# Gated cross-attention over masked context with a ternary feed-forward block

A Trainium2 kernel in Tile, and a series of changes to it. Each change is traced through the code, then its result is given.

The kernel ranks 16 batches by how many context keys the mask keeps and, in `compact_path`, gives each ranked slot a key budget from `CAPS`; a dense path is also built, and `n_odd` counts the slots whose kept keys do not fit or that keep none. For each slot it selects and gathers the kept rows, turns them into `ctxT`, `kT` and `v`, and TensorE computes scores, transposes and weighted sums into PSUM while VectorE, ScalarE and GpSimd do the softmax and evictions. Slots above 128 keys are stored in two blocks, and odd heads read the second block first through a repeated run of columns in the mask and `kT`. The last two slots share one gather. Tile orders all engines through its dependencies, and tags with few `bufs` rotate buffers between slots.

## The inputs

The reference program's inputs, by name, type and shape:

~~~text
x: float32 [16, 224, 512]
ctx_768: float32 [16, 750, 384]
mask_BxS2_bk0: bool [16, 750]
g_xattn: float32 [1]
g_ffn: float32 [1]
L0_xattn_W_q: float32 [512, 512]
L0_xattn_W_k: float32 [384, 512]
L0_xattn_W_v: float32 [384, 512]
L0_xattn_W_o: float32 [512, 512]
L0_xattn_b_o: float32 [512]
L0_ffn_w1: float32 [2048, 512]
L0_ffn_b1: float32 [2048]
L0_ffn_w2: float32 [512, 2048]
L0_ffn_b2: float32 [512]
~~~

## The kernel

This version passes the check below. Parts that the changes do not touch are left out, as marked.

~~~python
from contextlib import ExitStack
import concourse.bass as bass
import concourse.tile as tile
from concourse import mybir
from concourse.masks import make_identity
from concourse._compat import with_exitstack
F32 = mybir.dt.float32
BF16 = mybir.dt.bfloat16
AF = mybir.ActivationFunctionType
ALU = mybir.AluOpType
AX = mybir.AxisListType
HEADS = 8
DH = 64
EPS = 1e-5
FMAX = 3.4028234663852886e38
RND = 12582912.0
GROUP = 4
CAPS = (192,) * 8 + (128,) * 6 + (64,) * 2
F16 = mybir.dt.float16
F8 = mybir.dt.float8e4
def order_batches(ctx, tc, sh, mask, x, context):
    nc = tc.nc
    P = 128
    B, J = mask.shape
    S = x.shape[1]
    NJ = 6
    TJ = J // NJ
    const = sh.const
    sel = ctx.enter_context(tc.tile_pool(name="sel", bufs=1, side="right"))
    ps = ctx.enter_context(tc.tile_pool(name="ps_sel", bufs=1, space=bass.MemoryType.PSUM))
    m8 = sel.tile([B, J], mask.dtype, name="m8")
    nc.sync.dma_start(m8, mask)
    m = sel.tile([B, J], F16, name="m")
    def numbers(tile, pattern, base, step):
        nc.gpsimd.iota(
            tile, pattern=pattern, base=base, channel_multiplier=step, allow_small_or_imprecise_dtypes=True
        )
    number = sel.tile([B, 1], F32, name="number")
    numbers(number, [[0, 1]], 0, 1)
    across = sel.tile([B, B], F32, name="across")
    numbers(across, [[1, B]], 0, 0)
    number_of = sel.tile([B, P], F16, name="number_of")
    numbers(number_of, [[0, P]], 0, 1)
    spread_no = sel.tile([P, 4, 8], F32, name="spread_no")
    start = sel.tile([P, B], F32, name="start")
    numbers(start, [[-S, B]], 0, 0)
    at = sel.tile([P, 4, 8], F32, name="at_token")
    numbers(at, [[7 * P, 4], [P, 8]], 0, 1)
    def spread(dst, src, first, second):
        by4 = src.rearrange("p (g s) -> p g s", s=4)
        first.tensor_copy(
            dst.rearrange("p g (s two) -> p g s two", two=2), by4.unsqueeze(3).to_broadcast([P, 4, 4, 2])
        )
        first.tensor_copy(dst[96:128, :, 1:2], by4[96:128, :, 1:2])
        first.tensor_copy(dst[64:128, :, 3:4], by4[64:128, :, 2:3])
        second.tensor_copy(dst[32:64, :, 5:6], by4[32:64, :, 3:4])
        second.tensor_copy(dst[64:128, :, 5:6], by4[64:128, :, 3:4])
    sh.place = const.tile([P, 192], BF16, name="place")
    sh.place_f = const.tile([P, 320], BF16, name="place_f")
    spread(spread_no, start, nc.gpsimd, nc.gpsimd)
    nc.gpsimd.tensor_tensor(at, at, spread_no, ALU.add)
    tri = sel.tile([TJ, TJ], BF16, name="tri")
# ... lines 63 to 66 left out
    sh.one = one = const.tile([TJ, TJ], BF16, name="one")
    nc.gpsimd.memset(one, 1.0)
    cap = sel.tile([1, B], F32, name="cap")
    for s in range(B):
        if s == 0 or CAPS[s] != CAPS[s - 1]:
            nc.gpsimd.memset(cap[:, s:], CAPS[s] + 0.5)
    kept = sel.tile([B, 1], F32, name="kept_of")
    nc.vector.tensor_reduce(kept, m8, AX.X, ALU.add)
# ... lines 75 to 78 left out
    key = sel.tile([B, 1], F32, name="key")
    nc.vector.scalar_tensor_tensor(key, kept, float(B), number, ALU.mult, ALU.add)
    diag = sel.tile([B, B], F32, name="diag")
    keyed = nc.vector.tensor_scalar(diag, sh.ident[:B, :B], key, None, ALU.mult).ins
    pk = ps.tile([B, B], F32, name="pk")
    nc.tensor.matmul(pk, lhsT=sh.ones[:B, :B], rhs=diag, start=True, stop=True)
    above = sel.tile([B, B], F32, name="above")
    nc.vector.tensor_scalar(above, pk, key, None, ALU.is_gt)
    rank = sel.tile([B, 1], F32, name="rank")
    nc.vector.tensor_reduce(rank, above, AX.X, ALU.add)
    perm = sel.tile([B, B], F16, name="perm")
    nc.vector.tensor_scalar(perm, across, rank, None, ALU.is_equal)
    kept_bc = sel.tile([B, P], F16, name="kept_bc")
# ... lines 92 to 94 left out
    po = ps.tile([P, 2, B], F32, name="po")
    nc.tensor.matmul(po[:, 0, :], lhsT=kept_bc, rhs=perm, start=True, stop=True)
    nc.tensor.matmul(po[:, 1, :], lhsT=number_of, rhs=perm, start=True, stop=True)
    pm = ps.tile([P, NJ, B], F32, name="pm")
    for n in range(NJ):
        nc.tensor.matmul(pm[:TJ, n, :], lhsT=m[:, n * TJ : (n + 1) * TJ], rhs=perm, start=True, stop=True)
    mT = sel.tile([TJ, NJ, B], BF16, name="mT")
    nc.scalar.copy(mT, pm[:TJ])
    pc = ps.tile([P, NJ, B], F32, name="pc")
# ... lines 104 to 106 left out
    sh.upto = const.tile([TJ, NJ, B], F32, name="upto")
    nc.scalar.copy(sh.upto, pc[:TJ])
    sh.slots = const.tile([P, 2, B], F32, name="slots")
    nc.vector.tensor_copy(sh.slots, po)
    odd = sel.tile([1, 2, B], F32, name="odd")
    nc.vector.tensor_tensor(odd[:, 0, :], sh.slots[0:1, 0, :], cap, ALU.is_gt)
    nc.vector.tensor_scalar(odd[:, 1, :], sh.slots[0:1, 0, :], 0.5, None, ALU.is_lt)
    odds = sel.tile([1, 1], F32, name="odds")
    nc.vector.tensor_reduce(odds, odd, AX.XY, ALU.add)
    n_odd = const.tile([1, 1], mybir.dt.int32, name="n_odd")
    nc.vector.tensor_copy(n_odd, odds)
    sh.first = const.tile([P, B], F32, name="first")
    nc.scalar.activation(sh.first, sh.slots[:, 1, :], AF.Copy, scale=float(J))
    where = sel.tile([P, 4, 8], F32, name="where")
    spread(where, sh.slots[:, 1, :], nc.vector, nc.gpsimd)
    sh.token = const.tile([P, 4, 8], mybir.dt.int32, name="token")
# ... lines 123 to 153 left out
):
    nc = tc.nc
    P = 128
    D = x.shape[2]
    C = context.shape[2]
    FF = w1.shape[0]
    ND, NC, NF = D // P, C // P, FF // P
    sh = Shared()
    sh.FF, sh.D = FF, D
    sh.const = const = ctx.enter_context(tc.tile_pool(name="const", bufs=1))
    sh.w1_dram, sh.w2_dram = w1, w2
    sh.ident = const.tile([P, P], F32, name="ident")
    sh.ident16 = const.tile([P, P], BF16, name="ident16")
    sh.ones = const.tile([P, P], F32, name="ones")
    sh.mhalf = const.tile([P, 2], F32, name="mhalf")
    sh.wk = const.tile([P, NC, D], F32, name="wk_sb")
    sh.wv = const.tile([P, NC, D], F32, name="wv_sb")
    sh.wq = const.tile([P, ND, D], F32, name="wq_sb")
    sh.wo = const.tile([P, ND, D], F32, name="wo_sb")
    sh.w1T = const.tile([P, ND, FF], F8, name="w1T")
    sh.w2T = const.tile([P, NF, D], F8, name="w2T")
    sh.bo = const.tile([P, D], F32, name="bo_bc")
    sh.b1 = const.tile([P, FF], F32, name="b1_bc")
    sh.b2 = const.tile([P, D], F32, name="b2_bc")
    sh.tgates = const.tile([P, 2], F32, name="tgates")
    gates = const.tile([P, 2], F32, name="gates")
# ... lines 180 to 214 left out
def ternary_weights(tc, sh, gen, evict):
    nc = tc.nc
    P = 128
    FF, D = sh.FF, sh.D
    w1, w2, w1T, w2T, ones, ident16, const = sh.w1_dram, sh.w2_dram, sh.w1T, sh.w2T, sh.ones, sh.ident16, sh.const
    inv_sw = []
    with tc.tile_pool(name="prep", bufs=2) as prep:
        NPC = 4
        W = FF * D // P // NPC
        for wi, wsrc in enumerate((w1, w2)):
            raws = []
            sums = const.tile([P, NPC], F32, name=f"wsums_{wi}")
            for k in range(NPC):
                raw = prep.tile([P, W], F32, tag="raw", name=f"raw_{wi}_{k}", bufs=6)
# ... lines 229 to 237 left out
            tot = const.tile([P, 1], F32, name=f"wtot_{wi}")
# ... lines 239 to 241 left out
            mean = const.tile([P, 1], F32, name=f"wmean_{wi}")
            nc.vector.tensor_scalar(mean, pt, 1.0 / (FF * D), 1e-5, ALU.mult, ALU.max)
            sw = const.tile([P, 1], F32, name=f"sw_{wi}")
            nc.vector.reciprocal(sw, mean)
            isw = const.tile([P, 1], F32, name=f"isw_{wi}")
            nc.vector.reciprocal(isw, sw)
            inv_sw.append(isw)
            for k in range(NPC):
# ... lines 250 to 252 left out
                wq16 = prep.tile([P, W], BF16, tag="wq16", name=f"wq16_{wi}_{k}")
                nc.scalar.activation(wq16, raw, AF.Copy, bias=-RND)
                if wi == 0:
                    for half in range(2):
                        pt = gen([P, 2, 4, P], BF16, f"w1p_{k}_{half}")
                        for dd in range(2):
                            for a in range(4):
                                at = a * D + (2 * half + dd) * P
                                nc.tensor.transpose(pt[:, dd, a, :], wq16[:, at : at + P], ident16)
                        evict(
                            w1T[:, 2 * half : 2 * half + 2, k * 4 * P : (k + 1) * 4 * P],
                            pt.rearrange("p d a f -> p d (a f)"),
                        )
                else:
                    for half in range(2):
                        pt = gen([P, 8, P], BF16, f"w2p_{k}_{half}")
                        for f in range(8):
                            at = (8 * half + f) * P
                            nc.tensor.transpose(pt[:, f, :], wq16[:, at : at + P], ident16)
                        evict(w2T[:, 8 * half : 8 * half + 8, k * P : (k + 1) * P], pt)
    return inv_sw
def dense_path(ctx, tc, sh, x, context, mask, out):
    nc = tc.nc
    P = 128
    B, S, D = x.shape
    _, J, C = context.shape
    FF = sh.FF
    NQ = 2
    TQ = S // NQ
    NJ = 6
    TJ = J // NJ
    JH = J // 2
    ND = D // P
    NC = C // P
    NF = FF // P
    NP = HEADS // 2
    NB = 512
# ... lines 290 to 293 left out
    pa = ctx.enter_context(tc.tile_pool(name="pa", bufs=1))
    ps_sim = ctx.enter_context(tc.tile_pool(name="ps_sim", bufs=2, space=bass.MemoryType.PSUM))
    ps_gen = ctx.enter_context(tc.tile_pool(name="ps_gen", bufs=3, space=bass.MemoryType.PSUM))
    ps_av = ctx.enter_context(tc.tile_pool(name="ps_av", bufs=1, space=bass.MemoryType.PSUM))
    turn = [0]
    def evict(dst, src):
        turn[0] += 1
        kind = {"saturate": False} if dst.dtype == F8 else {}
        if turn[0] % 2:
            nc.vector.tensor_copy(dst, src, **kind)
        else:
            nc.scalar.copy(dst, src, **kind)
    def gen(shape, dtype, name):
        return ps_gen.tile(shape, dtype, tag="gen", name=name)
    def load_context(b):
        ctx_sb = pa.tile([TJ, NJ, C], F32, tag="ctx", name=f"ctx_{b}")
        nc.sync.dma_start(ctx_sb, context[b].rearrange("(n p) c -> p n c", p=TJ))
        return ctx_sb
    ctx0 = load_context(0)
    live = {}
    def steps_context(b, ctx_sb=None):
        st = live.setdefault(b, {})
        def load():
            st["ctx"] = ctx_sb if ctx_sb is not None else load_context(b)
            st["ctxT"] = pa.tile([P, NC, J], F32, tag="ctxT", name=f"ctxT_{b}")
            st["kT"] = pa.tile([P, NP, J], F32, tag="kv", name=f"kT_{b}", bufs=3)
        def trans(c, h):
            pt = gen([P, JH], F32, f"ctxp_{b}_{c}_{h}")
            for n in range(3):
                nc.tensor.transpose(
                    pt[:, n * TJ : (n + 1) * TJ],
                    st["ctx"][:, 3 * h + n, c * P : (c + 1) * P],
                    ident[:TJ, :TJ],
                )
            evict(st["ctxT"][:, c, h * JH : (h + 1) * JH], pt)
        def keys(p, h):
            pk = gen([P, JH], F32, f"kp_{b}_{p}_{h}")
            for c in range(NC):
                nc.tensor.matmul(
                    pk,
                    lhsT=wk_sb[:, c, p * P : (p + 1) * P],
                    rhs=st["ctxT"][:, c, h * JH : (h + 1) * JH],
                    start=(c == 0),
                    stop=(c == NC - 1),
                )
            evict(st["kT"][:, p, h * JH : (h + 1) * JH], pk)
# ... lines 340 to 343 left out
    def values(b):
        st = live[b]
        v_sb = pa.tile([TJ, NJ, D], F32, tag="kv", name=f"v_{b}", bufs=3)
        for n in range(NJ):
            pv = gen([TJ, D], F32, f"vp_{b}_{n}")
            for c in range(NC):
                nc.tensor.matmul(
                    pv,
                    lhsT=st["ctxT"][:, c, n * TJ : (n + 1) * TJ],
                    rhs=wv_sb[:, c, :],
                    start=(c == 0),
                    stop=(c == NC - 1),
                )
            evict(v_sb[:, n, :], pv)
        st["v"] = v_sb
# ... lines 359 to 362 left out
    pb = ctx.enter_context(tc.tile_pool(name="pb", bufs=1))
    def small(name, n=1):
        return pb.tile([TQ, n], F32, tag=f"s{n}", name=name, bufs=24 if n == 1 else 4)
    def rsqrt_into(dst, src, scale):
        nc.gpsimd.tensor_scalar(dst, src, scale, EPS, ALU.mult, ALU.add)
        nc.gpsimd.tensor_tensor(dst, dst, mhalf[:TQ, 0:1], ALU.pow)
    def layernorm(dst, src, name):
        stats = small(f"bs_{name}", 6)
        nc.vector.bn_stats(stats, src)
        mv = small(f"mv_{name}", 2)
        nc.vector.bn_aggr(mv, stats)
        rstd = small(f"rs_{name}")
        rsqrt_into(rstd, mv[:, 1:2], 1.0)
        nc.vector.tensor_scalar(dst, src, mv[:, 0:1], rstd, ALU.subtract, ALU.mult)
    def row(name):
        return pb.tile([TQ, D], F32, tag="row", name=name, bufs=4)
    def steps_query(b):
        st = live.setdefault(b, {})
        def load():
            st["y"] = []
            for q in range(NQ):
                y = pb.tile([TQ, D], F32, tag="y", name=f"y_{b}_{q}", bufs=2 * GROUP + 2)
                nc.sync.dma_start(y, x[b, q * TQ : (q + 1) * TQ, :])
                st["y"].append(y)
            mb = pb.tile([TQ, J], F32, tag="mask", name=f"mask_{b}", bufs=2)
# ... lines 388 to 390 left out
            st["qT"] = pb.tile([P, NP, S], F32, tag="qT", name=f"qT_{b}", bufs=2)
            st["xn"] = []
        def norm(q):
            xn = row(f"xn_{b}_{q}")
            layernorm(xn, st["y"][q], f"x_{b}_{q}")
            st["xn"].append(xn)
        def trans(q):
            if q == 0:
                st["xnT"] = pb.tile([P, ND, S], F32, tag="xnT", name=f"xnT_{b}", bufs=1)
            pt = gen([P, ND, TQ], F32, f"xnp_{b}_{q}")
            for d in range(ND):
                nc.tensor.transpose(
                    pt[:, d, :], st["xn"][q][:, d * P : (d + 1) * P], ident[:TQ, :TQ]
                )
            evict(st["xnT"][:, :, q * TQ : (q + 1) * TQ], pt)
# ... lines 406 to 421 left out
    def scores(b, q, p):
        st = live[b]
        sims = [
            ps_sim.tile([TQ, 2, NB], F32, tag="sim", name=f"sim_{b}_{q}_{p}_{j}") for j in range(2)
# ... lines 426 to 435 left out
        if p == 0:
            st["sum", q] = pb.tile([TQ, HEADS], F32, tag="sum", name=f"sum_{b}_{q}", bufs=3)
        probs = []
        for j in range(2):
            pr = pb.tile([TQ, J], F32, tag="p", name=f"p_{b}_{q}_{p}_{j}", bufs=4)
# ... lines 441 to 457 left out
    def weighted(b, q, p, probs):
        st = live[b]
        pT = []
        for g in range(3):
# ... lines 462 to 467 left out
            t = pb.tile([TJ, 4, TQ], F32, tag="pT", name=f"pT_{b}_{q}_{p}_{g}", bufs=4)
            evict(t, pt)
            pT.append(t)
        if p == 0:
            st["av", q] = ps_av.tile([TQ, D], F32, tag="av", name=f"av_{b}_{q}")
        for j in range(2):
            h = 2 * p + j
            for n in range(NJ):
                g, i = divmod(NJ * j + n, 4)
                nc.tensor.matmul(
                    st["av", q][:, h * DH : (h + 1) * DH],
                    lhsT=pT[g][:, i, :],
                    rhs=st["v"][:, n, h * DH : (h + 1) * DH],
                    start=(n == 0),
                    stop=(n == NJ - 1),
                )
        if p == NP - 1:
            rec = pb.tile([TQ, HEADS], F32, tag="sum", name=f"rec_{b}_{q}", bufs=3)
            nc.vector.reciprocal(rec, st["sum", q])
            xo = row(f"xo_{b}_{q}")
            nc.vector.tensor_tensor(
                xo.rearrange("t (h d) -> t h d", h=HEADS),
                st["av", q].rearrange("t (h d) -> t h d", h=HEADS),
                rec.unsqueeze(2).to_broadcast([TQ, HEADS, DH]),
                ALU.mult,
            )
            st["xo", q] = xo
    def project(b, q):
# ... lines 496 to 501 left out
        xoT = pb.tile([P, ND, TQ], F32, tag="pT", name=f"xoT_{b}_{q}", bufs=4)
        evict(xoT, pt)
        po = gen([TQ, D], F32, f"op_{b}_{q}")
        for d in range(ND):
# ... lines 506 to 527 left out
    def ffn_norm(b, q):
        nm = f"{b}_{q}"
        f = {}
        xn = row(f"fx_{nm}")
        layernorm(xn, live[b]["y"][q], f"f_{nm}")
        xq = pb.tile([TQ, D], BF16, tag="xq", name=f"xq_{nm}", bufs=2)
        r, sa, f["c1"] = quant_scales(xn, small(f"ss1_{nm}"), xq, D, inv_sw[0], f"1_{nm}")
        nc.vector.tensor_scalar(xn, xn, r, sa, ALU.mult, ALU.mult)
        nc.vector.tensor_scalar(xq, xn, RND, -RND, ALU.add, ALU.add)
        f["xq"] = xq
        return f
    def ffn_up(b, q, f):
# ... lines 540 to 543 left out
        xqT = pb.tile([P, ND, TQ], BF16, tag="xqT", name=f"xqT_{nm}", bufs=2)
        evict(xqT, pt)
        h = pa.tile([TQ, FF], F32, tag="kv", name=f"h_{nm}", bufs=3)
        for g in range(FF // (2 * NB)):
            ph = ps_sim.tile([TQ, 2, NB], F32, tag="sim", name=f"hp_{nm}_{g}")
            for i in range(2):
                at = (2 * g + i) * NB
                for d in range(ND):
# ... lines 552 to 557 left out
                    )
            cols = slice(2 * g * NB, 2 * (g + 1) * NB)
            nc.vector.scalar_tensor_tensor(
                h[:, cols], ph.rearrange("t i n -> t (i n)"), f["c1"], b1_bc[:, cols], ALU.mult, ALU.add
            )
        nc.scalar.activation(h, h, AF.Gelu)
        hq = pb.tile([TQ, FF], BF16, tag="hq", name=f"hq_{nm}", bufs=2)
# ... lines 565 to 569 left out
    def ffn_down(b, q, f):
        nm = f"{b}_{q}"
        hqT = pb.tile([P, NF, TQ], BF16, tag="hqT", name=f"hqT_{nm}", bufs=1)
        for g in range(NF // 8):
            pt = gen([P, 8, TQ], BF16, f"hqp_{nm}_{g}")
            for i in range(8):
                at = (8 * g + i) * P
                nc.tensor.transpose(pt[:, i, :], f["hq"][:, at : at + P], ident16[:TQ, :TQ])
            evict(hqT[:, 8 * g : 8 * g + 8, :], pt)
        po = gen([TQ, D], F32, f"fp_{nm}")
        for k in range(NF):
# ... lines 581 to 589 left out
    NU = NQ * NP
# ... lines 591 to 626 left out
def compact_path(ctx, tc, sh, x, context, out, late_loads, stages):
    nc = tc.nc
    P = 128
    B, S, D = x.shape
    _, J, C = context.shape
    FF = sh.FF
    NQ = 2
    TQ = S // NQ
    NJ = 6
    TJ = J // NJ
    ND = D // P
    NC = C // P
    NF = FF // P
    NP = HEADS // 2
    NB = 512
    NTOK = B * S // P
    RING = 4 * S
# ... lines 644 to 647 left out
    across = ctx.enter_context(tc.tile_pool(name="across", bufs=1))
    xoT = across.tile([P, NP, RING], F32, name="xoT")
    early = xoT.rearrange("p n k -> p (n k)")
    first = ExitStack()
    pa = first.enter_context(tc.tile_pool(name="first", bufs=1, side="right"))
    ps_gen = first.enter_context(tc.tile_pool(name="ps_first", bufs=2, space=bass.MemoryType.PSUM))
    load = {"v": 0.0, "s": 0.0}
    latest = {}
    def evict(dst, src, cols):
        kind = {"saturate": False} if dst.dtype == F8 else {}
        v, s = 80 + 1.2 * cols, 90 + 1.0 * cols
        if load["v"] + v <= load["s"] + s:
            load["v"] += v
            latest["v"] = nc.vector.tensor_copy(dst, src, **kind).ins
        else:
            load["s"] += s
            latest["s"] = nc.scalar.copy(dst, src, **kind).ins
    def gen(shape, dtype, name):
        return ps_gen.tile(shape, dtype, tag="gen", name=name)
    def wide(shape, dtype, name):
        return ps_sim.tile(shape, dtype, tag="sim", name=name)
    def numbers(tile, pattern, base, step):
        nc.gpsimd.iota(
            tile, pattern=pattern, base=base, channel_multiplier=step, allow_small_or_imprecise_dtypes=True
        )
    def pow_half(dst):
        nc.gpsimd.tensor_tensor(dst, dst, sh.mhalf[:, : dst.shape[1]], ALU.pow)
    def small(name, n=2):
        return pa.tile([P, n], F32, tag=f"s{n}", name=name, bufs=24 if n == 2 else 6)
    def token(t):
        return sh.token[:, t // 7, t % 7 : t % 7 + 1]
    x_rows = x.rearrange("b s d -> (b s) d")
    out_rows = out.rearrange("b s d -> (b s) d")
    def fetch_x(dst, t):
        nc.gpsimd.indirect_dma_start(
            out=dst,
            out_offset=None,
            in_=x_rows,
            in_offset=bass.IndirectOffsetOnAxis(ap=token(t), axis=0),
            bounds_check=B * S - 1,
            oob_is_err=False,
        )
    live = [{} for _ in range(B + 1)]
    kctx = context.rearrange("b j c -> (b j) c")
    def width(s):
        return 2 * CAPS[s] if s == B - 2 else CAPS[s]
    def rows_of(s, t):
        return min(width(s) - t * P, P)
    def home(s):
        return live[min(s, B - 2)], CAPS[s] if s == B - 1 else 0
    def select(s):
        if s == B - 1:
            return
        st = live[s]
        cap = width(s)
        nt = 2 if cap > P else 1
        parts = [(s, slice(0, cap))]
        if s == B - 2:
            parts = [(s, slice(0, CAPS[s])), (s + 1, slice(CAPS[s], cap))]
        ind = pa.tile([TJ, NJ, 192], BF16, tag="ind", name=f"ind_{s}", bufs=1)
        for n in range(NJ):
            for b, at in parts:
                nc.vector.tensor_scalar(
                    ind[:, n, at], sh.place[:TJ, : at.stop - at.start], sh.upto[:, n, b : b + 1], None, ALU.is_ge
# ... lines 712 to 724 left out
        if s > 1:
            keys = pa.tile([P, 2], I32, tag="keys", name=f"keys_{s}", bufs=3)
        else:
            keys = across.tile([P, 2], I32, name=f"keys_{s}")
        for t in range(nt):
            rows = rows_of(s, t)
            for b, at in parts if len(parts) > 1 else [(s, slice(0, rows))]:
                nc.vector.tensor_scalar(
                    keys[at, t : t + 1],
                    pi[at, t : t + 1],
                    float(J - 1),
# ... lines 736 to 738 left out
                )
        st["keys"] = keys
        if s > 1:
            mb = pa.tile([TQ, 320], F32, tag="mask", name=f"mask_{s}", bufs=1)
        else:
            mb = early[:TQ, 2 * RING + 2 * s * S : 2 * RING + 2 * s * S + 320]
        if nt > 1:
            parts = [(s, slice(0, 320))]
        for b, at in parts:
            nc.vector.tensor_scalar(
                mb[:, at],
# ... lines 750 to 756 left out
    def gather(s):
        if s == B - 1:
            return
        st = live[s]
        nt = 2 if width(s) > P else 1
        if s:
            kept = pa.tile([P, 2, C], F32, tag="ctx", name=f"ctx_{s}", bufs=2)
        else:
            kept = early[:, 2 * D : 2 * D + 2 * C].rearrange("p (t c) -> p t c", t=2)
        for t in range(nt):
            rows = rows_of(s, t)
            nc.gpsimd.indirect_dma_start(
                out=kept[:rows, t, :],
                out_offset=None,
                in_=kctx,
                in_offset=bass.IndirectOffsetOnAxis(ap=st["keys"][:rows, t : t + 1], axis=0),
                bounds_check=B * J - 1,
                oob_is_err=False,
            )
        st["ctx"] = kept
    def context_pieces(s):
        if s == B - 1:
            return []
        st = live[s]
        cap = width(s)
        nt = 2 if cap > P else 1
        def trans(c0, c1):
            if c0 == 0:
                st["ctxT"] = pa.tile([P, NC, 192], F32, tag="ctxT", name=f"ctxT_{s}", bufs=1)
                st["kT"] = pa.tile([P, NP, 320], F32, tag="kT", name=f"kT_{s}", bufs=2)
                st["v"] = pa.tile([P, D], F32, tag="v", name=f"v_{s}", bufs=2)
            pt = gen([P, c1 - c0, cap], F32, f"ctxp_{s}_{c0}")
            for c in range(c0, c1):
                for t in range(nt):
# ... lines 791 to 795 left out
                    )
            evict(st["ctxT"][:, c0:c1, :cap], pt, (c1 - c0) * cap)
        def keys(p0):
            pk = gen([P, 2, cap], F32, f"kp_{s}_{p0}")
            for p in (p0, p0 + 1):
                for c in range(NC):
                    nc.tensor.matmul(
                        pk[:, p - p0, :],
                        lhsT=sh.wk[:, c, p * P : (p + 1) * P],
                        rhs=st["ctxT"][:, c, :cap],
                        start=(c == 0),
                        stop=(c == NC - 1),
                    )
            evict(st["kT"][:, p0 : p0 + 2, :cap], pk, 2 * cap)
            if cap > P:
                evict(st["kT"][DH:, p0 : p0 + 2, 192:], pk[DH:, :, :P], 2 * P)
        def values():
            w = rows_of(s, 0)
            pv = gen([P, D], F32, f"vp_{s}")
            for c in range(NC):
                nc.tensor.matmul(
                    pv[:w], lhsT=st["ctxT"][:, c, :w], rhs=sh.wv[:, c, :], start=(c == 0), stop=(c == NC - 1)
                )
            evict(st["v"][:w], pv[:w], D)
        def values_rest():
            pv = gen([P, NP, DH], F32, f"vr_{s}")
            for c in range(NC):
                by = sh.wv[:, c, :].rearrange("p (i j d) -> p i j d", j=2, d=DH)
                for j in range(2):
                    nc.tensor.matmul(
                        pv[j * DH : (j + 1) * DH],
                        lhsT=st["ctxT"][:, c, P:],
                        rhs=by[:, :, j, :],
                        start=(c == 0),
                        stop=(c == NC - 1),
                    )
            st["v_rest"] = pa.tile([P, NP, DH], F32, tag="v_rest", name=f"v_rest_{s}", bufs=2)
            evict(st["v_rest"], pv, D // 2)
        pieces = [(0.5 * nt, lambda: trans(0, 2)), (0.3 * nt, lambda: trans(2, 3))]
        pieces += [(0.01 * cap, lambda p=p: keys(p)) for p in (0, 2)]
        pieces.append((1.5, values))
        if nt > 1:
# ... lines 838 to 840 left out
    def fetch(i):
        if i:
            xp = pa.tile([P, 2, D], F32, tag="x", name=f"x_{i}", bufs=3)
        else:
            xp = early[:, : 2 * D].rearrange("p (k d) -> p k d", k=2)
        for k in range(2):
            fetch_x(xp[:, k, :], 2 * i + k)
        normed[i] = xp
    def norm(i, ks=(0, 1)):
        xp = normed[i]
        name = f"x{i}_{ks[0]}"
        part = slice(ks[0], ks[-1] + 1)
        mv = small(f"mv_{name}", 4).rearrange("p (k n) -> p k n", k=2)
        for k in ks:
# ... lines 855 to 867 left out
    def norm_first(k):
        xp = normed[0]
        st = small(f"bs_x0_{k}", 6)
        nc.vector.bn_stats(st, xp[:, k, :])
        mv = small(f"mv_x0_{k}", 4)
        nc.vector.bn_aggr(mv[:, :2], st)
        rstd = small(f"rs_x0_{k}")
        nc.vector.tensor_scalar(rstd[:, :1], mv[:, 1:2], EPS, None, ALU.add)
        power = nc.gpsimd.tensor_tensor(rstd[:, :1], rstd[:, :1], sh.mhalf[:, :1], ALU.pow)
        last = nc.vector.tensor_scalar(xp[:, k, :], xp[:, k, :], mv[:, 0:1], rstd[:, :1], ALU.subtract, ALU.mult)
        return power.ins, last.ins
    def slot_xnT(s):
        if "xnT" not in live[s]:
            live[s]["xnT"] = pa.tile([P, ND, S], F32, tag="xnT", name=f"xnT_{s}", bufs=2)
        return live[s]["xnT"]
    def turn(t):
# ... lines 884 to 887 left out
        while a < (t + 1) * P:
            s = a // S
            b = min((t + 1) * P, (s + 1) * S)
            evict(
                slot_xnT(s)[:, :, a - s * S : b - s * S],
                pt[:, :, a - t * P : b - t * P],
# ... lines 894 to 896 left out
    def query_pieces(s):
        st = live[s]
        def query(p):
            if p == 0:
                st["qT"] = pa.tile([P, NP, S], F32, tag="qT", name=f"qT_{s}", bufs=2)
            pq = gen([P, 2, S], F32, f"qp_{s}_{p}")
            for i in range(2):
                for d in range(ND):
# ... lines 905 to 910 left out
                    )
            evict(st["qT"][:, p : p + 2, :], pq, 2 * S)
        pieces = [(0.4, lambda t=t: turn(t)) for t in tiles_of(s)]
        pieces += [(3.0, lambda p=p: query(p)) for p in (0, 2)]
        return pieces
    def tiles_of(s):
        return range(-(-s * S // P), -(-(s + 1) * S // P))
    def norm_pieces(s):
        pieces = []
        for t in tiles_of(s):
            if t % 2 == 0:
                pieces.append((0.0, lambda t=t: norm(t // 2)))
                if t // 2 + 2 < NTOK // 2:
                    pieces.append((0.0, lambda t=t: fetch(t // 2 + 2)))
        return pieces
    UNITS = [(q, u) for u in range(2) for q in range(NQ)]
    def scores(s, n):
        st = live[s]
        keys, first = home(s)
        cap = CAPS[s]
        q, u = UNITS[n]
        sim = wide([TQ, 2, 2, 256], F32, f"sim_{s}_{n}")
        begin = P if cap > P else 0
        for i in range(2):
            p = 2 * u + i
            for j in range(2):
                nc.tensor.matmul(
                    sim[:, j, i, :cap],
                    lhsT=st["qT"][j * DH : (j + 1) * DH, p, q * TQ : (q + 1) * TQ],
                    rhs=keys["kT"][j * DH : (j + 1) * DH, p, first + j * begin : first + j * begin + cap],
                    start=True,
                    stop=True,
                )
        probs = pa.tile([TQ, 4, 192], F32, tag="p", name=f"p_{s}_{n}", bufs=3)
        total = small(f"sum_{s}_{n}", 4)
        for i in range(2):
            for j in range(2):
                h = 2 * i + j
                nmax = pa.tile([TQ, 1], F32, tag="nm", name=f"nm_{s}_{n}_{h}", bufs=12)
                nc.vector.tensor_tensor_reduce(
                    out=probs[:, h, :cap],
                    in0=sim[:, j, i, :cap],
                    in1=keys["mask"][:, first + j * begin : first + j * begin + cap],
                    scale=-(DH**-0.5),
                    scalar=FMAX,
                    op0=ALU.add,
# ... lines 957 to 959 left out
                nc.scalar.activation(
                    probs[:, h, :cap],
                    probs[:, h, :cap],
                    AF.Exp,
                    bias=nmax,
# ... lines 965 to 969 left out
        nc.gpsimd.tensor_tensor(
            probs[:, :, first : first + cap],
            probs[:, :, :cap],
            rec[:TQ].unsqueeze(2).to_broadcast([TQ, 4, cap]),
            ALU.mult,
        )
        load["v"] += 4 * (150 + 1.05 * cap + 83) + 150
        load["s"] += 4 * (250 + 0.96 * cap + 187)
        st["p", n] = probs
    def turn_probs(s, n):
        st = live[s]
        q, u = UNITS[n]
        cols = slice(q * TQ, (q + 1) * TQ)
        probs = st.pop(("p", n))
        if n == 0:
            st["pT"] = pa.tile([P, 12, S], F32, tag="pT", name=f"pT_{s}", bufs=1)
        w = min(CAPS[s], P)
        at = slice(home(s)[1], home(s)[1] + w)
        pt = gen([P, 4, TQ], F32, f"ptp_{s}_{n}")
        for h in range(4):
            c = CAPS[s] - w if h % 2 else 0
            nc.tensor.transpose(pt[: at.stop, h, :], probs[:, h, c : c + at.stop], ident[:TQ, :TQ])
        evict(st["pT"][at, 4 * u : 4 * u + 4, cols], pt[at], 4 * TQ)
        if CAPS[s] > P:
            pt = gen([P, 2, TQ], F32, f"ptr_{s}_{n}")
            for i in range(2):
# ... lines 996 to 998 left out
                )
            evict(st["pT"][:, 8 + 2 * u : 10 + 2 * u, cols], pt, 2 * TQ)
    def weighted(s):
        st = live[s]
        rest = CAPS[s] > P
        values, first = home(s)
        keys = slice(first, first + min(CAPS[s], P))
        av = wide([P, 2, NB], F32, f"av_{s}")
        by = av[:, :, : 2 * S].rearrange("p a (i q) -> p a i q", i=2)
        for a in range(2):
            for i in range(2):
                p = 2 * a + i
                for j in range(2):
                    rows = slice((a ^ j) * DH, ((a ^ j) + 1) * DH)
                    last = nc.tensor.matmul(
                        by[rows, a, i, :],
                        lhsT=values["v"][keys, (2 * p + j) * DH : (2 * p + j + 1) * DH],
                        rhs=st["pT"][keys, 2 * p + j, :],
                        start=(i == 0),
                        stop=(not rest and i == 1),
                    )
        if rest:
            for i in range(2):
                for a in range(2):
                    p = 2 * a + i
                    for j in range(2):
                        keys = slice(j * DH, (j + 1) * DH)
                        rows = slice((a ^ j) * DH, ((a ^ j) + 1) * DH)
                        last = nc.tensor.matmul(
                            by[rows, a, i, :],
                            lhsT=st["v_rest"][keys, p, :],
                            rhs=st["pT"][keys, 8 + p, :],
                            start=False,
                            stop=(i == 1),
# ... lines 1033 to 1035 left out
        for a in range(2):
            evict(xoT[:, 2 * a : 2 * a + 2, at : at + S], by[:, a], 2 * S)
    def attention_pieces(s):
        a = 4.0 if CAPS[s] > P else 2.6
        t = 0.8 if CAPS[s] > P else 0.5
        c = 1.4 if CAPS[s] > P else 1.0
        def both(n):
            scores(s, n)
            scores(s, n + 1)
        def wait():
            pass
# ... lines 1047 to 1054 left out
    def residual(i):
        f = pairs[i] = {}
        f["y"] = y = late["rows"].tile([P, 2, D], F32, tag="y", name=f"y_{i}", bufs=3)
        for k in range(2):
            fetch_x(y[:, k, :], 2 * i + k)
        for k in range(2):
            nc.gpsimd.tensor_tensor(y[:, k, :], y[:, k, :], sh.bo, ALU.add)
    def project(i, k):
        y = pairs[i]["y"]
        at = (2 * i + k) * P % RING
        po = gen([P, D], F32, f"op_{i}_{k}")
        for d in range(ND):
            last = nc.tensor.matmul(
                po, lhsT=xoT[:, d, at : at + P], rhs=sh.wo[:, d, :], start=(d == 0), stop=(d == ND - 1)
            )
        nc.vector.scalar_tensor_tensor(y[:, k, :], po, sh.tgates[:, 0:1], y[:, k, :], ALU.mult, ALU.add)
        load["v"] += 700
        return last.ins
    def quantiser(amax, part, least, name):
        k = small(f"k_{name}")
        nc.vector.tensor_scalar(k[:, part], amax[:, part], least, 1.0 / 127.0, ALU.max, ALU.mult)
        nc.vector.reciprocal(k[:, part], k[:, part])
        load["v"] += 300
        return k
    def unquantiser(amax, r, part, isw, name):
        c = small(f"c_{name}")
        nc.gpsimd.tensor_tensor(c[:, part], amax[:, part], r[:, part], ALU.mult)
        nc.gpsimd.tensor_scalar(c[:, part], c[:, part], 1e-5, None, ALU.max)
        latest["p"] = nc.gpsimd.tensor_scalar(c[:, part], c[:, part], isw, None, ALU.mult).ins
        return c
    def normalise(i, ks=(0, 1)):
        f = pairs[i]
        y = f["y"]
        name = f"{i}_{ks[0]}"
        part = slice(ks[0], ks[-1] + 1)
        mv = small(f"mv_y{name}", 4).rearrange("p (k n) -> p k n", k=2)
        if ks[0] == 0:
            f["fx"] = late["rows"].tile([P, 2, D], F32, tag="hq", name=f"fx_{i}", bufs=3)
            f["xq"] = pa.tile([P, 2, D], BF16, tag="xq", name=f"xq_{i}", bufs=3)
            f["xqT"] = pa.tile([P, 2 * ND, P], BF16, tag="xq", name=f"xqT_{i}", bufs=3)
# ... lines 1095 to 1119 left out
    def turn_rows(i, k):
        f = pairs[i]
        pt = gen([P, ND, P], BF16, f"xqp_{i}_{k}")
        for d in range(ND):
            nc.tensor.transpose(pt[:, d, :], f["xq"][:, k, d * P : (d + 1) * P], ident16)
        nc.scalar.copy(f["xqT"][:, k * ND : (k + 1) * ND, :], pt)
    def up(i, k, g):
        f = pairs[i]
        if g == 0:
            f["h", k] = pa.tile([P, FF], F32, tag="h", name=f"h_{i}_{k}", bufs=2)
        h = f["h", k]
        ph = wide([P, 2, NB], F32, f"hp_{i}_{k}_{g}")
        for n in range(2):
            at = (2 * g + n) * NB
            for d in range(ND):
# ... lines 1135 to 1140 left out
                )
        cols = slice(2 * g * NB, 2 * (g + 1) * NB)
        nc.vector.scalar_tensor_tensor(
            h[:, cols], ph.rearrange("t i n -> t (i n)"), f["c1", k], sh.b1[:, cols], ALU.mult, ALU.add
# ... lines 1145 to 1147 left out
    def turn_by_tensor(i, k):
        f = pairs[i]
        hq, hqT = f["hq", k], f["hqT", k]
        for g in range(2):
            pt = gen([P, NF // 2, P], BF16, f"hqp_{i}_{k}_{g}")
            for n in range(NF // 2):
                at = g * FF // 2 + n * P
                f["turned"] = nc.tensor.transpose(pt[:, n, :], hq[:, at : at + P], ident16).ins
            turned = nc.scalar.copy(hqT[:, g * NF // 2 : (g + 1) * NF // 2, :], pt)
        return turned.ins
    def gelu(i, ks=(0, 1)):
        f = pairs[i]
        name = f"{i}_{ks[0]}"
        part = slice(ks[0], ks[-1] + 1)
        ss = small(f"ss_{name}")
        amax = small(f"a2_{name}")
# ... lines 1164 to 1166 left out
        for k in ks:
            h = f["h", k]
            nc.vector.tensor_reduce(amax[:, k : k + 1], h, AX.X, ALU.max, apply_absolute_value=True)
            scale = quantiser(amax, slice(k, k + 1), 1e-5 * EPS**0.5, f"2_{i}_{k}")
            hq = late["rows"].tile([P, FF], BF16, tag="hq", name=f"hq_{i}_{k}", bufs=3)
            nc.vector.tensor_scalar(hq.bitcast(I16), h, scale[:, k : k + 1], None, ALU.mult)
            f["hqT", k] = hqT = late["rows"].tile([P, NF, P], BF16, tag="hqT", name=f"hqT_{i}_{k}", bufs=2)
# ... lines 1174 to 1190 left out
    def up_last(i, k):
        f = pairs[i]
        if k == 0:
            place = pa.tile([P, 12, S], F32, tag="pT", name="h_last", bufs=1)
# ... lines 1195 to 1198 left out
        for g in range(2):
            ph = wide([P, 2, NB], F32, f"hp_{i}_{k}_{g}")
            for n in range(2):
                at = (2 * g + n) * NB
                for d in range(ND):
# ... lines 1204 to 1209 left out
                    )
            cols = slice(2 * g * NB, 2 * (g + 1) * NB)
            nc.vector.scalar_tensor_tensor(
                h[:, cols], ph.rearrange("t i n -> t (i n)"), f["c1", k], sh.b1[:, cols], ALU.mult, ALU.add
# ... lines 1214 to 1217 left out
    def maxima(i, k):
        f = pairs[i]
        for g in range(2):
            cols = slice(2 * g * NB, 2 * (g + 1) * NB)
            nc.vector.tensor_reduce(
                f["most", k][:, g : g + 1], f["h", k][:, cols], AX.X, ALU.max, apply_absolute_value=True
            )
    def gelu_last(i, k):
        f = pairs[i]
        name = f"{i}_{k}"
        part = slice(k, k + 1)
        h = f["h", k]
        amax = small(f"a2_{name}")
        nc.vector.tensor_reduce(amax[:, part], f["most", k], AX.X, ALU.max)
        scale = quantiser(amax, part, 1e-5 * EPS**0.5, f"2_{name}")
        hq = late["rows"].tile([P, FF], BF16, tag="hq", name=f"hq_{name}", bufs=3)
        f["hqT", k] = hqT = late["rows"].tile([P, NF, P], BF16, tag="hqT", name=f"hqT_{name}", bufs=2)
        half = FF // 2
        for g in range(2):
            cols = slice(g * half, (g + 1) * half)
            nc.vector.tensor_scalar(hq.bitcast(I16)[:, cols], h[:, cols], scale[:, part], None, ALU.mult)
            rounded = nc.vector.tensor_copy(hq[:, cols], hq.bitcast(I16)[:, cols])
        f["hq", k], f["a2", k] = hq, amax[:, part]
        return rounded.ins
    def mean_square(i, k):
# ... lines 1243 to 1245 left out
        for g in range(2):
            junk = pa.tile([P, 2, D], F32, tag="x", name=f"sq_{name}_{g}", bufs=3)
# ... lines 1248 to 1257 left out
    def measure_last(i, k):
        f = pairs[i]
        c = unquantiser(f["a2", k], f["r2", k], slice(0, 1), sh.isw[1], f"2_{i}_{k}")
        f["c2", k] = c[:, 0:1]
        return latest["p"]
# ... lines 1263 to 1292 left out
    NPAIR = NTOK // 2
    def up_pieces(i):
        p = []
        for k in range(2):
            p += [(1.8, lambda g=g, k=k: up(i, k, g)) for g in range(2)]
            p.append((0.0, lambda k=k: gelu(i, (k,))))
        return p
    def down_pieces(i):
        def both(k):
            down(i, k)
            store(i, k)
        return [(3.5, lambda k=k: both(k)) for k in range(2)]
    def project_pieces(i):
        p = [(1.8, lambda k=k: project(i, k)) for k in range(2)]
        return p + [(0.0, lambda: normalise(i))]
    def last_slot(i):
        ups = up_pieces(i - 1)
        def norm(k):
            late["normed"] = normalise(i, (k,))
        def gelu_behind():
            with tc.issue_after(late["normed"]):
                gelu(i - 1, (1,))
# ... lines 1315 to 1318 left out
    W = 1024
    NPC = FF * D // P // W
# ... lines 1321 to 1323 left out
    def load_weights(wi, c):
        raws[wi, c] = raw = late["raw"].tile([P, W], F32, tag="raw", name=f"raw_{wi}_{c}", bufs=NPC)
# ... lines 1326 to 1334 left out
    def sum_weights(wi, c):
        if c == 0:
            weight_sums.append(pa.tile([P, NPC], F32, name=f"wsums_{wi}"))
        if c == 1:
            late["junk"] = pa.tile([P, FF], F32, tag="h", name=f"junk_{wi}", bufs=2)
# ... lines 1340 to 1347 left out
    def scale_weights(wi):
# ... lines 1349 to 1354 left out
        sw = pa.tile([P, 1], F32, name=f"sw_{wi}")
        nc.vector.reciprocal(sw, mean[:, 0:1])
        isw = pa.tile([P, 1], F32, name=f"isw_{wi}")
# ... lines 1358 to 1365 left out
    def round_weights(wi, c):
        raw = raws.pop((wi, c))
        quantised[wi, c] = w16 = pa.tile([P, W], BF16, tag="xq", name=f"w16_{wi}_{c}", bufs=3)
        nc.vector.tensor_scalar(raw.bitcast(I32), raw, weight_scale[wi], None, ALU.mult)
        nc.vector.tensor_scalar(w16, raw.bitcast(I32), 1.0, -1.0, ALU.min, ALU.max)
        load["v"] += 1400
    def turn_weights(wi, c):
        w16 = quantised.pop((wi, c))
        pt = gen([P, 8, P], BF16, f"wp_{wi}_{c}")
        if wi == 0:
            for d in range(ND):
                for a in range(2):
                    at = a * D + d * P
                    nc.tensor.transpose(pt[:, 2 * d + a, :], w16[:, at : at + P], ident16)
            evict(w1T[:, :, c * 2 * P : (c + 1) * 2 * P], pt.rearrange("p (d a) f -> p d (a f)", d=ND), 8 * P)
        else:
            for f in range(8):
                nc.tensor.transpose(pt[:, f, :], w16[:, f * P : (f + 1) * P], ident16)
            f = c % 2 * 8
            evict(w2T[:, f : f + 8, c // 2 * P : (c // 2 + 1) * P], pt, 8 * P)
    def weight_pieces(wi):
        p = []
# ... lines 1388 to 1435 left out
    pa = ctx.enter_context(tc.tile_pool(name="pa", bufs=1))
    ps_sim = ctx.enter_context(tc.tile_pool(name="ps_sim", bufs=2, space=bass.MemoryType.PSUM))
    ps_gen = ctx.enter_context(tc.tile_pool(name="ps_gen", bufs=4, space=bass.MemoryType.PSUM))
    with ExitStack():
        fetch(1)
        gather(1)
        fetch(2)
    late["stage"] = ExitStack()
    late["raw"] = late["stage"].enter_context(tc.tile_pool(name="raw", bufs=1, reuse_waits="tile"))
# ... lines 1445 to 1470 left out
    for s in range(B):
# ... lines 1472 to 1500 left out
        if s == 1:
            late["stage"].close()
            late["rows"] = ctx.enter_context(tc.tile_pool(name="rows", bufs=1))
# ... lines 1504 to 1577 left out
_INS = [
# ... lines 1579 to 1582 left out
_OUTS = [((16, 224, 512), "float32")]
def kernel(**inputs):
# ... lines 1585 to 1591 left out
    for name in _INS:
        a = _np.ascontiguousarray(inputs[name])
        arrays[f"in_{name}_dram"] = a
        args.append(nc.dram_tensor(f"in_{name}_dram", a.shape, _mybir.dt.from_np(a.dtype), kind="ExternalInput").ap())
    for i, (shape, dtype) in enumerate(_OUTS):
        dt = _mybir.dt.from_np(_np.dtype(dtype))
        args.append(nc.dram_tensor(f"out_{i}_dram", shape, dt, kind="ExternalOutput").ap())
# ... lines 1599 to 1604 left out
~~~

## The check

Each version is built for the chip and then run in the instruction-level simulator with its race detector on. The run must end, and the outputs must be finite and agree with the reference within bounds. A version can fail by a data race (a PSUM bank conflict among them), a semaphore race, a deadlock, NaN or inf, wrong values, a read of memory that it has not written, or a refusal by the build. The simulator fills memory that was never written with NaN and refuses most reads of bytes that still belong to an earlier tile. Tile gives a tile its slot at its first write; tiles of one tag take their slots in the order in which the code first writes them, while other ready work may be reordered; a deadlock over slots is found when the kernel is built.

## Change 1, to the kernel above

~~~diff
--- before.py
+++ after.py
@@ -15,7 +15,7 @@
 FMAX = 3.4028234663852886e38
 RND = 12582912.0
 GROUP = 4
-CAPS = (192,) * 8 + (128,) * 6 + (64,) * 2
+CAPS = (188, 188, 184, 180, 176, 168, 156, 148, 128, 124, 116, 104, 92, 80, 64, 64)
 F16 = mybir.dt.float16
 F8 = mybir.dt.float8e4
 def order_batches(ctx, tc, sh, mask, x, context):
@@ -690,7 +690,7 @@
     live = [{} for _ in range(B + 1)]
     kctx = context.rearrange("b j c -> (b j) c")
     def width(s):
-        return 2 * CAPS[s] if s == B - 2 else CAPS[s]
+        return 2 * CAPS[s] if s == B - 2 else 192 if CAPS[s] > P else CAPS[s]
     def rows_of(s, t):
         return min(width(s) - t * P, P)
     def home(s):
@@ -743,7 +743,7 @@
         else:
             mb = early[:TQ, 2 * RING + 2 * s * S : 2 * RING + 2 * s * S + 320]
         if nt > 1:
-            parts = [(s, slice(0, 320))]
+            parts = [(s, slice(0, CAPS[s])), (s, slice(CAPS[s], CAPS[s] + P))]
         for b, at in parts:
             nc.vector.tensor_scalar(
                 mb[:, at],
@@ -796,19 +796,20 @@
                     )
             evict(st["ctxT"][:, c0:c1, :cap], pt, (c1 - c0) * cap)
         def keys(p0):
-            pk = gen([P, 2, cap], F32, f"kp_{s}_{p0}")
+            n = CAPS[s] if cap > P else cap
+            pk = gen([P, 2, n], F32, f"kp_{s}_{p0}")
             for p in (p0, p0 + 1):
                 for c in range(NC):
                     nc.tensor.matmul(
                         pk[:, p - p0, :],
                         lhsT=sh.wk[:, c, p * P : (p + 1) * P],
-                        rhs=st["ctxT"][:, c, :cap],
+                        rhs=st["ctxT"][:, c, :n],
                         start=(c == 0),
                         stop=(c == NC - 1),
                     )
-            evict(st["kT"][:, p0 : p0 + 2, :cap], pk, 2 * cap)
-            if cap > P:
-                evict(st["kT"][DH:, p0 : p0 + 2, 192:], pk[DH:, :, :P], 2 * P)
+            evict(st["kT"][:, p0 : p0 + 2, :n], pk, 2 * n)
+            if n > P:
+                evict(st["kT"][DH:, p0 : p0 + 2, n : n + P], pk[DH:, :, :P], 2 * P)
         def values():
             w = rows_of(s, 0)
             pv = gen([P, D], F32, f"vp_{s}")
@@ -1022,7 +1023,7 @@
                 for a in range(2):
                     p = 2 * a + i
                     for j in range(2):
-                        keys = slice(j * DH, (j + 1) * DH)
+                        keys = slice(j * DH, j * DH + CAPS[s] - P)
                         rows = slice((a ^ j) * DH, ((a ^ j) + 1) * DH)
                         last = nc.tensor.matmul(
                             by[rows, a, i, :],
~~~

The change gives each slot its own entry in `CAPS`, keeps `width` at 192 above `P`, places the second runs of the mask and `kT` at `CAPS[s]`, and shortens the rest contraction in `weighted`. Two things are to be checked: whether the mask and `kT` hold the same key in every column that `scores` reads, and whether every column of `probs` that `turn_probs` transposes has been written.

For slot 0 `n` is 188. `keys` writes keys 0 to 187 to `kT[:, p0 : p0 + 2, :n]` and keys 0 to 127 to columns 188 to 315 of `kT[DH:]`. The mask parts `slice(0, CAPS[s])` and `slice(CAPS[s], CAPS[s] + P)` cover the same columns. With `begin` 128, odd heads read columns 128 to 315 of both: keys 128 to 187, then 0 to 127. Mask and `kT` agree.

The `tensor_tensor_reduce`, the `Exp` and the GpSimd multiply write `probs` only below `cap`, columns 0 to 187. The tile `ptr_0_0` is `[P, 2, TQ]` and its `evict` copies all 128 rows; the first 64 pair with the even heads' half of `v_rest`, so they are the even head's columns 128 to 191. Columns 188 to 191 were never written, so rows 60 to 63 come out NaN.

The Trainium skill, "TensorE: Matmul & The Clock Gate", gives a transpose as in.T times identity, so the NaN stays in those rows. The shortened `keys` slice skips them: a chip would not be harmed, but the simulator's rule is broken.

Verdict: it produces NaN or inf.

Result: the version produced NaN or inf.

~~~text
NonfiniteError: ptr_0_0_683 has 896 nan elements, 3.125%
~~~

## Change 2, to the kernel above

~~~diff
--- before.py
+++ after.py
@@ -15,7 +15,7 @@
 FMAX = 3.4028234663852886e38
 RND = 12582912.0
 GROUP = 4
-CAPS = (192,) * 8 + (128,) * 6 + (64,) * 2
+CAPS = (188, 188, 184, 180, 176, 168, 156, 148, 128, 124, 116, 104, 92, 80, 64, 64)
 F16 = mybir.dt.float16
 F8 = mybir.dt.float8e4
 def order_batches(ctx, tc, sh, mask, x, context):
@@ -690,7 +690,7 @@
     live = [{} for _ in range(B + 1)]
     kctx = context.rearrange("b j c -> (b j) c")
     def width(s):
-        return 2 * CAPS[s] if s == B - 2 else CAPS[s]
+        return 2 * CAPS[s] if s == B - 2 else 192 if CAPS[s] > P else CAPS[s]
     def rows_of(s, t):
         return min(width(s) - t * P, P)
     def home(s):
@@ -743,7 +743,7 @@
         else:
             mb = early[:TQ, 2 * RING + 2 * s * S : 2 * RING + 2 * s * S + 320]
         if nt > 1:
-            parts = [(s, slice(0, 320))]
+            parts = [(s, slice(0, CAPS[s])), (s, slice(CAPS[s], CAPS[s] + P))]
         for b, at in parts:
             nc.vector.tensor_scalar(
                 mb[:, at],
@@ -796,19 +796,20 @@
                     )
             evict(st["ctxT"][:, c0:c1, :cap], pt, (c1 - c0) * cap)
         def keys(p0):
-            pk = gen([P, 2, cap], F32, f"kp_{s}_{p0}")
+            n = CAPS[s] if cap > P else cap
+            pk = gen([P, 2, n], F32, f"kp_{s}_{p0}")
             for p in (p0, p0 + 1):
                 for c in range(NC):
                     nc.tensor.matmul(
                         pk[:, p - p0, :],
                         lhsT=sh.wk[:, c, p * P : (p + 1) * P],
-                        rhs=st["ctxT"][:, c, :cap],
+                        rhs=st["ctxT"][:, c, :n],
                         start=(c == 0),
                         stop=(c == NC - 1),
                     )
-            evict(st["kT"][:, p0 : p0 + 2, :cap], pk, 2 * cap)
-            if cap > P:
-                evict(st["kT"][DH:, p0 : p0 + 2, 192:], pk[DH:, :, :P], 2 * P)
+            evict(st["kT"][:, p0 : p0 + 2, :n], pk, 2 * n)
+            if n > P:
+                evict(st["kT"][DH:, p0 : p0 + 2, n : n + P], pk[DH:, :, :P], 2 * P)
         def values():
             w = rows_of(s, 0)
             pv = gen([P, D], F32, f"vp_{s}")
@@ -1022,7 +1023,7 @@
                 for a in range(2):
                     p = 2 * a + i
                     for j in range(2):
-                        keys = slice(j * DH, (j + 1) * DH)
+                        keys = slice(j * DH, j * DH + CAPS[s] - P)
                         rows = slice((a ^ j) * DH, ((a ^ j) + 1) * DH)
                         last = nc.tensor.matmul(
                             by[rows, a, i, :],
@@ -1437,6 +1438,9 @@
     ps_sim = ctx.enter_context(tc.tile_pool(name="ps_sim", bufs=2, space=bass.MemoryType.PSUM))
     ps_gen = ctx.enter_context(tc.tile_pool(name="ps_gen", bufs=4, space=bass.MemoryType.PSUM))
     with ExitStack():
+        for k in range(3):
+            gap = pa.tile([TQ, 4, 192], F32, tag="p", name=f"gap_{k}", bufs=3)
+            nc.vector.memset(gap[:, 0::2, CAPS[7]:], 0.0)
         fetch(1)
         gather(1)
         fetch(2)
~~~

The change adopts finer `CAPS`, lays the mask, `kT` and the rest contraction out by `CAPS[s]`, and clears the even heads' tails in three `gap` tiles of tag `p`. Two things are to be checked: whether those clears cover every column of `probs` that `turn_probs` reads but `scores` leaves unwritten, and whether the mask and `kT` agree on key order for each head.

The wide slots are 0 to 7, with caps from 188 down to 148, and `scores` writes each head below `cap`. The 128 rows of `ptr` take the even head's columns 128 to 191 and the odd head's columns 0 to 63. The odd ones lie below every wide cap, and in these slots the `ptp` transposes end at 128 for even heads and at `CAPS[s]` for odd ones. What remains is `cap` to 191 of heads 0 and 2, beginning at 148 or later.

Three `gap` tiles of tag `p` with `bufs=3` are first written before any `probs`, one per slot, and `gap[:, 0::2, CAPS[7]:]` zeroes exactly heads 0 and 2 from column 148. Tile gives each later tile its slot at its first write, so these bytes hold only zeros or older finite probabilities, and `j * DH + CAPS[s] - P` keeps those rows out of the contraction.

`kT[DH:]` restarts at `n` = `CAPS[s]`, and the second mask part starts at the same column. Even heads read keys 0 to `CAPS[s]` - 1; odd heads read from column 128, the rest keys and then keys 0 to 127, in both. `width` stays 192, so `ctxT[:, c, P:]` is fully written.

Verdict: it passes the check.

Result: the version passed the check.

## Change 3, on top of change 2

~~~diff
--- before.py
+++ after.py
@@ -1023,7 +1023,7 @@
                 for a in range(2):
                     p = 2 * a + i
                     for j in range(2):
-                        keys = slice(j * DH, j * DH + CAPS[s] - P)
+                        keys = slice(j * DH, (j + 1) * DH)
                         rows = slice((a ^ j) * DH, ((a ^ j) + 1) * DH)
                         last = nc.tensor.matmul(
                             by[rows, a, i, :],
~~~

The change makes the rest matmuls in `weighted` contract over all `DH` rows of each half instead of the first `CAPS[s] - P`. Two things are to be checked: whether the additional rows of `pT` contribute nothing to `by` for both values of `j`, and whether the tails cleared through `gap` are still zero when slots of tag `p` are reused across differing `CAPS`.

In slot 0 an odd head's `probs` hold keys 128 to 187 in columns 0 to 59 and keys 0 to 127 from column 60, as `c = CAPS[s] - w` says. The rest block of `pT` takes that head's columns 0 to 63 into rows 64 to 127, so rows 124 to 127 are the probabilities of keys 0 to 3. The slice `(j + 1) * DH` now multiplies them by `v_rest` rows computed from `ctxT` columns 188 to 191, places beyond the cap. Keys 0 to 3 were already counted through `values["v"]`. In slot 7, with cap 148, 44 such rows are added. For j = 1 the additional rows do contribute.

For j = 0 the surplus rows come from the even head's columns `CAPS[s]` to 191. Columns 188 to 191 stay zero, because no cap exceeds 188. Slot 0 writes four `probs` tiles through three buffers, so columns 148 to 187 lose their zeros at once. Slot 2, with cap 184, finds in columns 184 to 187 what earlier slots wrote. The sums in `by` are wrong in the wide slots.

Verdict: it gives wrong values.

Result: the version gave wrong values.

~~~text
output 0 (16, 224, 512): relative error 5.866e-02 (under 2e-2 is asked for); farthest at (14, 145, 273): -1.8662118911743164 for -1.0566567182540894
~~~

## Change 4, on top of change 2

~~~diff
--- before.py
+++ after.py
@@ -690,7 +690,7 @@
     live = [{} for _ in range(B + 1)]
     kctx = context.rearrange("b j c -> (b j) c")
     def width(s):
-        return 2 * CAPS[s] if s == B - 2 else 192 if CAPS[s] > P else CAPS[s]
+        return 2 * CAPS[s] if s == B - 2 else CAPS[s]
     def rows_of(s, t):
         return min(width(s) - t * P, P)
     def home(s):
@@ -743,7 +743,7 @@
         else:
             mb = early[:TQ, 2 * RING + 2 * s * S : 2 * RING + 2 * s * S + 320]
         if nt > 1:
-            parts = [(s, slice(0, CAPS[s])), (s, slice(CAPS[s], CAPS[s] + P))]
+            parts = [(s, slice(0, 320))]
         for b, at in parts:
             nc.vector.tensor_scalar(
                 mb[:, at],
~~~

The change makes `width` return `CAPS[s]` for slots above `P` and writes the wide mask as one run of 320 columns again. Two things are to be checked: whether `trans` writes every column of `ctxT` that `values_rest` reads, and whether each mask column that `scores` uses describes the key that `kT` holds in that column.

For slot 0 `width` now returns 188, so in `context_pieces` `cap` is 188. `trans` evicts into `st["ctxT"][:, c0:c1, :cap]`, columns 0 to 187 of a tile made `[P, NC, 192]`. `keys` reads `:n` with `n` = 188, which is covered. `values_rest` loads `lhsT=st["ctxT"][:, c, P:]`, columns 128 to 191, 64 of them, and the last four, 188 to 191, were not written in this tile. The simulator refuses that read in slot 0. Taken alone it would not harm a chip: those columns become `v_rest` rows 60 to 63 and 124 to 127, which the contraction of `CAPS[s] - P` = 60 rows skips.

The mask is a second fault. `kT[DH:]` restarts at column 188 with key 0, while the 320-column run is laid out as 192 places and then 128 more. Odd heads read columns 128 to 315, so columns 188 to 191 meet keys 0 to 3 with the mask of places 188 to 191. This concerns only values and reads nothing unwritten, so the read of `ctxT` stops the version first.

Verdict: it reads memory that it has not written, or goes out of bounds.

Result: the version read memory that it had not written, or went out of bounds.

~~~text
RuntimeError: Attempt to read data for sbuf tensor ctxT_0_355 (id: 75) accessed memory that's partially uninitialized
~~~

## Change 5, on top of change 2

~~~diff
--- before.py
+++ after.py
@@ -690,7 +690,7 @@
     live = [{} for _ in range(B + 1)]
     kctx = context.rearrange("b j c -> (b j) c")
     def width(s):
-        return 2 * CAPS[s] if s == B - 2 else 192 if CAPS[s] > P else CAPS[s]
+        return 2 * CAPS[s] if s == B - 2 else CAPS[s]
     def rows_of(s, t):
         return min(width(s) - t * P, P)
     def home(s):
~~~

The change makes `width` return `CAPS[s]` instead of 192 for slots above `P`, so selection, gather and transposes cover only that many keys. Two things are to be checked: whether the `v_rest` rows that `weighted` contracts all come from gathered keys, and whether every column of `ctxT[:, c, P:]` that `values_rest` reads has been written.

For slot 0 `width` is 188, so `rows_of(0, 1)` is 60 and `gather` brings 128 rows and then 60. In `weighted` the rest slice is `slice(j * DH, j * DH + CAPS[s] - P)`, 60 rows in each half, which match places 128 to 187. Every `v_rest` row that is contracted comes from a gathered key, so the first place holds.

`trans` ends with `evict(st["ctxT"][:, c0:c1, :cap], pt, (c1 - c0) * cap)`, which fills columns 0 to 187 of the 192 that the tile has. `keys` asks for `:n`, also 188. `values_rest` still takes `lhsT=st["ctxT"][:, c, P:]`, the open slice to column 191. Columns 188 to 191 of slot 0's `ctxT` have not been written when this matmul reads them, and the read is refused.

Only the simulator's rule is broken here. The Trainium skill, "TensorE: Matmul & The Clock Gate", defines a matmul as lhsT.T @ rhs, so those four columns reach only rows 60 to 63 of each half of `v_rest`, and `weighted` leaves them out.

Verdict: it reads memory that it has not written, or goes out of bounds.

Result: the version read memory that it had not written, or went out of bounds.

~~~text
RuntimeError: Attempt to read data for sbuf tensor ctxT_0_357 (id: 75) accessed memory that's partially uninitialized
~~~

## Change 6, on top of change 2

~~~diff
--- before.py
+++ after.py
@@ -743,7 +743,7 @@
         else:
             mb = early[:TQ, 2 * RING + 2 * s * S : 2 * RING + 2 * s * S + 320]
         if nt > 1:
-            parts = [(s, slice(0, CAPS[s])), (s, slice(CAPS[s], CAPS[s] + P))]
+            parts = [(s, slice(0, 320))]
         for b, at in parts:
             nc.vector.tensor_scalar(
                 mb[:, at],
@@ -1438,9 +1438,6 @@
     ps_sim = ctx.enter_context(tc.tile_pool(name="ps_sim", bufs=2, space=bass.MemoryType.PSUM))
     ps_gen = ctx.enter_context(tc.tile_pool(name="ps_gen", bufs=4, space=bass.MemoryType.PSUM))
     with ExitStack():
-        for k in range(3):
-            gap = pa.tile([TQ, 4, 192], F32, tag="p", name=f"gap_{k}", bufs=3)
-            nc.vector.memset(gap[:, 0::2, CAPS[7]:], 0.0)
         fetch(1)
         gather(1)
         fetch(2)
~~~

The change writes the wide mask as one run of 320 columns again and removes the loop that clears the `gap` tiles. Two things are to be checked: whether every column of `probs` that `turn_probs` transposes is written without that loop, and whether each mask column that `scores` reads matches the key `kT` holds there when `CAPS[s]` is below 192.

In slot 0 `cap` in `scores` is 188, and the `tensor_tensor_reduce`, the `Exp` and the multiply into `probs[:, :, first : first + cap]` all stop at column 187. `probs` is `[TQ, 4, 192]`. In `turn_probs` the tile `ptr_0_0` has 128 rows, all copied by its `evict`; rows 0 to 63 are the even head's keys from `P` on, columns 128 to 191. With the loop gone, columns 188 to 191 of heads 0 and 2 in the first tile of tag `p` are memory never written, NaN in the simulator, and rows 60 to 63 of the transpose output are NaN. `weighted` contracts only `CAPS[s] - P` = 60 rows, so this read alone would not harm a chip.

The mask is a second fault. Its single run restarts at column 192, while `kT[DH:]` restarts at `n` = 188. For odd heads, columns 188 to 191 hold keys 0 to 3 but are masked as places 188 to 191, and the columns after them are shifted by four. That changes weights with finite numbers and raises nothing in `scores`, so the `evict` of the transpose output is where the version stops.

Verdict: it produces NaN or inf.

Result: the version produced NaN or inf.

~~~text
NonfiniteError: ptr_0_0_679 has 896 nan elements, 3.125%
~~~
